# DLRM tower kernel: reordered step schedule, the one-hot and hi/lo split work divided into separate stages, merged id loads and later zeroing

A Trainium2 kernel in raw Bass, reviewed for correctness before it was run.

## The reference

~~~python
import numpy as np
import jax
import jax.numpy as jnp
def _softmax(x, axis=-1):
    return jax.nn.softmax(x, axis=axis)
def _gelu(x):
    return jax.nn.gelu(x, approximate=True)
def _silu(x):
    return jax.nn.silu(x)
def _sigmoid(x):
    return jax.nn.sigmoid(x)
def _layernorm(x, axis=-1, eps=1e-05):
    m = jnp.mean(x, axis=axis, keepdims=True)
    v = jnp.var(x, axis=axis, keepdims=True)
    return (x - m) / jnp.sqrt(v + eps)
def _scatter_add(tgt, idx, src, axis=0):
    return tgt.at[idx].add(src)
def _segment_sum(src, seg, n):
    return jax.ops.segment_sum(src, seg, n)
kernel_name = 'mk_dlrm_tower_d1_rec_r8_f451dc'
def setup_inputs(seed: int=0):
    np.random.seed(seed)
    _w = jnp.asarray
    def _rec_inputs():
        import jax
        import jax.numpy as jnp
        _tk = jax.random.key(seed)
        dense_ctx = jax.random.normal(jax.random.fold_in(_tk, 190), (512, 16), jnp.float32)
        ids = jnp.stack([jax.random.randint(jax.random.fold_in(_tk, 200 + f), (512,), 0, v, jnp.int32) for f, v in enumerate([1000, 1250, 1000, 1250, 125000, 1250, 1250, 12500, 12500, 1000, 12500, 1000, 1250, 1250, 1000, 1250, 12500, 1250, 12500, 12500, 1250, 1000, 1250, 1250, 1000, 12500, 1000])], axis=1)
        tbl_0 = 0.05 * jax.random.normal(jax.random.fold_in(_tk, 500 + 0), (1000, 128), jnp.float32)
        tbl_1 = 0.05 * jax.random.normal(jax.random.fold_in(_tk, 500 + 1), (1250, 128), jnp.float32)
        tbl_2 = 0.05 * jax.random.normal(jax.random.fold_in(_tk, 500 + 2), (1000, 128), jnp.float32)
        tbl_3 = 0.05 * jax.random.normal(jax.random.fold_in(_tk, 500 + 3), (1250, 128), jnp.float32)
        tbl_4 = 0.05 * jax.random.normal(jax.random.fold_in(_tk, 500 + 4), (125000, 128), jnp.float32)
        tbl_5 = 0.05 * jax.random.normal(jax.random.fold_in(_tk, 500 + 5), (1250, 128), jnp.float32)
        tbl_6 = 0.05 * jax.random.normal(jax.random.fold_in(_tk, 500 + 6), (1250, 128), jnp.float32)
        tbl_7 = 0.05 * jax.random.normal(jax.random.fold_in(_tk, 500 + 7), (12500, 128), jnp.float32)
        tbl_8 = 0.05 * jax.random.normal(jax.random.fold_in(_tk, 500 + 8), (12500, 128), jnp.float32)
        tbl_9 = 0.05 * jax.random.normal(jax.random.fold_in(_tk, 500 + 9), (1000, 128), jnp.float32)
        tbl_10 = 0.05 * jax.random.normal(jax.random.fold_in(_tk, 500 + 10), (12500, 128), jnp.float32)
        tbl_11 = 0.05 * jax.random.normal(jax.random.fold_in(_tk, 500 + 11), (1000, 128), jnp.float32)
        tbl_12 = 0.05 * jax.random.normal(jax.random.fold_in(_tk, 500 + 12), (1250, 128), jnp.float32)
        tbl_13 = 0.05 * jax.random.normal(jax.random.fold_in(_tk, 500 + 13), (1250, 128), jnp.float32)
        tbl_14 = 0.05 * jax.random.normal(jax.random.fold_in(_tk, 500 + 14), (1000, 128), jnp.float32)
        tbl_15 = 0.05 * jax.random.normal(jax.random.fold_in(_tk, 500 + 15), (1250, 128), jnp.float32)
        tbl_16 = 0.05 * jax.random.normal(jax.random.fold_in(_tk, 500 + 16), (12500, 128), jnp.float32)
        tbl_17 = 0.05 * jax.random.normal(jax.random.fold_in(_tk, 500 + 17), (1250, 128), jnp.float32)
        tbl_18 = 0.05 * jax.random.normal(jax.random.fold_in(_tk, 500 + 18), (12500, 128), jnp.float32)
        tbl_19 = 0.05 * jax.random.normal(jax.random.fold_in(_tk, 500 + 19), (12500, 128), jnp.float32)
        tbl_20 = 0.05 * jax.random.normal(jax.random.fold_in(_tk, 500 + 20), (1250, 128), jnp.float32)
        tbl_21 = 0.05 * jax.random.normal(jax.random.fold_in(_tk, 500 + 21), (1000, 128), jnp.float32)
        tbl_22 = 0.05 * jax.random.normal(jax.random.fold_in(_tk, 500 + 22), (1250, 128), jnp.float32)
        tbl_23 = 0.05 * jax.random.normal(jax.random.fold_in(_tk, 500 + 23), (1250, 128), jnp.float32)
        tbl_24 = 0.05 * jax.random.normal(jax.random.fold_in(_tk, 500 + 24), (1000, 128), jnp.float32)
        tbl_25 = 0.05 * jax.random.normal(jax.random.fold_in(_tk, 500 + 25), (12500, 128), jnp.float32)
        tbl_26 = 0.05 * jax.random.normal(jax.random.fold_in(_tk, 500 + 26), (1000, 128), jnp.float32)
        _rk = jax.random.fold_in(_tk, 7)
        W_top1 = 0.0521996 * jax.random.normal(jax.random.fold_in(_tk, 801), (367, 512), jnp.float32)
        W_top2 = 0.0441942 * jax.random.normal(jax.random.fold_in(_tk, 802), (512, 256), jnp.float32)
        W_top3 = 0.0625 * jax.random.normal(jax.random.fold_in(_tk, 803), (256, 1), jnp.float32)
        b_top1 = jnp.zeros((512,), jnp.float32)
        b_top2 = jnp.zeros((256,), jnp.float32)
        return (dense_ctx, ids, tbl_0, tbl_1, tbl_2, tbl_3, tbl_4, tbl_5, tbl_6, tbl_7, tbl_8, tbl_9, tbl_10, tbl_11, tbl_12, tbl_13, tbl_14, tbl_15, tbl_16, tbl_17, tbl_18, tbl_19, tbl_20, tbl_21, tbl_22, tbl_23, tbl_24, tbl_25, tbl_26, W_top1, b_top1, W_top2, b_top2, W_top3)
    dense_ctx, ids, tbl_0, tbl_1, tbl_2, tbl_3, tbl_4, tbl_5, tbl_6, tbl_7, tbl_8, tbl_9, tbl_10, tbl_11, tbl_12, tbl_13, tbl_14, tbl_15, tbl_16, tbl_17, tbl_18, tbl_19, tbl_20, tbl_21, tbl_22, tbl_23, tbl_24, tbl_25, tbl_26, W_top1, b_top1, W_top2, b_top2, W_top3 = _rec_inputs()
    def _L0_rec_setup():
        import jax, jax.numpy as jnp
        import numpy as np
        NUM_FEAS = 27
        key = jax.random.key(seed)
        inputs = jax.random.normal(key, (4096, NUM_FEAS, 128), dtype=jnp.float32)
        return {'inputs': inputs}
    _L0_rec_all = _L0_rec_setup()
    _L0_rec_in = {k: v for k, v in _L0_rec_all.items() if k in ()}
    del _L0_rec_all
    return {'dense_ctx': dense_ctx, 'ids': ids, 'tbl_0': tbl_0, 'tbl_1': tbl_1, 'tbl_2': tbl_2, 'tbl_3': tbl_3, 'tbl_4': tbl_4, 'tbl_5': tbl_5, 'tbl_6': tbl_6, 'tbl_7': tbl_7, 'tbl_8': tbl_8, 'tbl_9': tbl_9, 'tbl_10': tbl_10, 'tbl_11': tbl_11, 'tbl_12': tbl_12, 'tbl_13': tbl_13, 'tbl_14': tbl_14, 'tbl_15': tbl_15, 'tbl_16': tbl_16, 'tbl_17': tbl_17, 'tbl_18': tbl_18, 'tbl_19': tbl_19, 'tbl_20': tbl_20, 'tbl_21': tbl_21, 'tbl_22': tbl_22, 'tbl_23': tbl_23, 'tbl_24': tbl_24, 'tbl_25': tbl_25, 'tbl_26': tbl_26, 'W_top1': W_top1, 'b_top1': b_top1, 'W_top2': W_top2, 'b_top2': b_top2, 'W_top3': W_top3}
def reference(dense_ctx, ids, tbl_0, tbl_1, tbl_2, tbl_3, tbl_4, tbl_5, tbl_6, tbl_7, tbl_8, tbl_9, tbl_10, tbl_11, tbl_12, tbl_13, tbl_14, tbl_15, tbl_16, tbl_17, tbl_18, tbl_19, tbl_20, tbl_21, tbl_22, tbl_23, tbl_24, tbl_25, tbl_26, W_top1, b_top1, W_top2, b_top2, W_top3):
    import jax
    import jax.numpy as jnp
    def _L0_rec_ref(inputs):
        import jax, jax.numpy as jnp
        import numpy as np
        NUM_FEAS = 27
        n = inputs.shape[1]
        dot = jnp.einsum('bnd,bmd->bnm', inputs, inputs)
        iu, ju = jnp.triu_indices(n, k=1)
        return dot[:, iu, ju]
    e = jnp.stack([tbl_0[ids[:, 0]], tbl_1[ids[:, 1]], tbl_2[ids[:, 2]], tbl_3[ids[:, 3]], tbl_4[ids[:, 4]], tbl_5[ids[:, 5]], tbl_6[ids[:, 6]], tbl_7[ids[:, 7]], tbl_8[ids[:, 8]], tbl_9[ids[:, 9]], tbl_10[ids[:, 10]], tbl_11[ids[:, 11]], tbl_12[ids[:, 12]], tbl_13[ids[:, 13]], tbl_14[ids[:, 14]], tbl_15[ids[:, 15]], tbl_16[ids[:, 16]], tbl_17[ids[:, 17]], tbl_18[ids[:, 18]], tbl_19[ids[:, 19]], tbl_20[ids[:, 20]], tbl_21[ids[:, 21]], tbl_22[ids[:, 22]], tbl_23[ids[:, 23]], tbl_24[ids[:, 24]], tbl_25[ids[:, 25]], tbl_26[ids[:, 26]]], axis=1)
    z = _L0_rec_ref(e)
    z = z.reshape(z.shape[0], -1)
    h = jnp.concatenate([z, dense_ctx], axis=1)
    h = jnp.maximum(h @ W_top1 + b_top1, 0.0)
    h = jnp.maximum(h @ W_top2 + b_top2, 0.0)
    y = h @ W_top3
    return y
_drawn_inputs = setup_inputs
def setup_inputs(seed=0):
    import zlib
    import numpy as np
    out = dict(_drawn_inputs(seed))
    spreads = {'b_top1': (0.0, 0.1), 'b_top2': (0.0, 0.1)}
    factors = {}
    for name, (base, spread) in spreads.items():
        noise = np.random.default_rng([zlib.crc32(name.encode()), seed]).standard_normal(out[name].shape)
        drawn = base * np.exp(spread * noise) if base else spread * noise
        out[name] = jnp.asarray(drawn.astype(out[name].dtype))
    for name, factor in factors.items():
        out[name] = (out[name] * factor).astype(out[name].dtype)
    return out
~~~

## The kernel before

This version passed the check below.

~~~python
import concourse.bass as bass
from concourse import mybir
from contextlib import ExitStack
FP32 = mybir.dt.float32
FP32R = mybir.dt.float32r
INT32 = mybir.dt.int32
ALU = mybir.AluOpType
ACT = mybir.ActivationFunctionType
P = 128
B = 512
D = 128
F = 27
FP = 32
NCTX = 16
NPAIR = F * (F - 1) // 2
H1, H2 = 512, 256
J1, J2 = H1 // P, H2 // P
CH = B // P
NS = 4
NQ = P // NS
GB = 4
GF = 4
N_PICK = 9
PICK_LOW = 5
SPLIT = 15
TABLE_ROWS = 1250
RING = 10
ACT_HOT = 2
KT = 3
LOW = range(1, SPLIT)
HIGH = range(SPLIT, F)
LOW_STEPS = (len(LOW) + 3) // 4
HIGH_ROWS = [SPLIT + KT * g + KT - 1 for g in range(4)]
def high_place(n):
    return divmod(n - SPLIT, KT)
def low_place(n):
    return (n - 1) % 4, (n - 1) // 4
def pack_free_rows():
    free = [[32 - HIGH_ROWS[g], 32 * g + HIGH_ROWS[g], t] for g in range(4) for t in range(KT)]
    slots = {}
    for n in reversed(LOW):
        room = min((f for f in free if f[0] >= n), key=lambda f: f[0])
        slots[n] = (room[1], room[2])
        room[0] -= n
        room[1] += n
    ctx, row = [], 0
    for room in sorted(free, key=lambda f: -f[0]):
        k = min(room[0], NCTX - row)
        if k > 0:
            ctx.append((row, k, room[1], room[2]))
            row += k
    return slots, ctx
LOW_AT, CTX_AT = pack_free_rows()
def plan_features(rows):
    order = sorted(range(F), key=lambda f: (rows[f], f))
    picked, gathered = sorted(order[:N_PICK]), sorted(order[N_PICK:])
    n_low = SPLIT - PICK_LOW
    return picked[:PICK_LOW] + gathered[:n_low] + gathered[n_low:] + picked[PICK_LOW:]
PICK_POS = list(range(PICK_LOW)) + list(range(F - N_PICK + PICK_LOW, F))
GATHER_POS = range(PICK_LOW, F - N_PICK + PICK_LOW)
LOW_GROUPS = [range(a, min(a + GF, SPLIT)) for a in range(PICK_LOW, SPLIT, GF)]
GROUPS = LOW_GROUPS + [range(a, min(a + GF, GATHER_POS[-1] + 1)) for a in range(SPLIT, GATHER_POS[-1] + 1, GF)]
LATE = range(SPLIT, GATHER_POS[-1] + 1)
class GramStep:
    def __init__(self, chunk, q0, nq, parts):
        self.chunk, self.q0, self.nq, self.parts = chunk, q0, nq, parts
        self.n0 = 1 if "low" in parts else SPLIT
        self.n1 = F if "high" in parts else SPLIT
        self.per_bank = nq // GB
        self.width = NS * (self.n1 - self.n0)
STEPS = [("pick", i) for i in range(7)]
STEPS += [("turn", 0, k) for k in range(len(GROUPS))]
STEPS += [("pick", i) for i in range(7, N_PICK)]
GRAMS = []
for c in range(CH):
    nlow = len(LOW_GROUPS)
    if c < CH - 1:
        first, second = GramStep(c, 0, NQ // 2, ("low", "high")), GramStep(c, NQ // 2, NQ // 2, ("low", "high"))
        between = [("turn", 1, k) for k in range(3)] if c == 0 else [("layer1", c - 1)]
        after = [("turn", 1, k) for k in range(3, len(GROUPS))] if c == 0 else [("layer2", c - 1)] + [
            ("turn", c + 1, k) for k in range(len(GROUPS) if c + 1 < CH - 1 else nlow)] + [("layer3", c - 1)]
    else:
        first, second = GramStep(c, 0, NQ, ("low",)), GramStep(c, 0, NQ, ("high",))
        between = [("layer1", c - 1), ("turn", c, nlow), ("layer2", c - 1)] + [
            ("turn", c, k) for k in range(nlow + 1, len(GROUPS))] + [("layer3", c - 1)]
        after = [("layer1", c), ("layer2", c), ("layer3", c)]
    STEPS += [("gram", len(GRAMS))] + between + [("gram", len(GRAMS) + 1)] + after
    GRAMS += [first, second]
FILLS = [s for s in STEPS if s[0] in ("pick", "turn")]
def fill_evicted(fill):
    kind = FILLS[fill][0]
    return kind, sum(1 for s in FILLS[:fill + 1] if s[0] == kind)
def turns_evicted(chunk, k):
    return 1 + [s for s in FILLS if s[0] == "turn"].index(("turn", chunk, k))
def build(nc, ids, ids_t, tables, feature, ctx_t, w1, b1, w2, b2, w3, out):
    with ExitStack() as stack:
        def sbuf(name, shape, dt=FP32):
            return stack.enter_context(nc.sbuf_tensor(name, shape, dt))
        def psum(name, shape):
            return stack.enter_context(nc.psum_tensor(name, shape, FP32))
        def sem(name):
            return stack.enter_context(nc.semaphore(name))
        picked = [tables[feature[pos]] for pos in PICK_POS]
        blocks = [-(-t.shape[0] // P) for t in picked]
        parts = [t.shape[0] // b for t, b in zip(picked, blocks)]
        assert all(p * b == t.shape[0] for p, b, t in zip(parts, blocks, picked))
        first_block = [sum(blocks[:i]) for i in range(N_PICK + 1)]
        max_blocks = max(blocks)
        spread = P - 16
        idx = sbuf("idx", [P, CH, F], INT32)
        ids_all = sbuf("ids_all", [P, N_PICK, B], INT32)
        row_of = {b: sbuf(f"row_of_{b}", [P, b]) for b in sorted(set(blocks))}
        minus_row = {b: sbuf(f"minus_row_{b}", [P, b]) for b in sorted(set(blocks))}
        table = sbuf("table", [P, 2, max_blocks, D])
        table_hi = sbuf("table_hi", [P, 2, max_blocks, D], FP32R)
        table_lo = sbuf("table_lo", [P, 2, max_blocks, D], FP32R)
        hot = sbuf("hot", [P, RING, B], FP32R)
        distance = sbuf("distance", [P, B])
        ident = sbuf("ident", [P, P])
        rows = sbuf("rows", [P, CH, len(GATHER_POS), D])
        emb = sbuf("emb", [P, CH, NQ, NS, FP])
        z = sbuf("z", [P, KT, B])
        z_low = sbuf("z_low", [P, LOW_STEPS, B])
        w1s = sbuf("w1s", [P, KT, H1])
        w2s = sbuf("w2s", [P, J1, H2])
        w3s = sbuf("w3s", [P, J2])
        b1s = sbuf("b1s", [P, J1])
        b2s = sbuf("b2s", [P, J2])
        h1 = sbuf("h1", [P, 2, J1, P])
        h2 = sbuf("h2", [P, 2, J2, P])
        y = sbuf("y", [1, B])
        turn_bank = [psum(f"turn_bank_{i}", [P, GF, P]) for i in range(2)]
        gram = psum("gram", [P, GB, 512])
        p1 = psum("p1", [P, J1, P])
        p2 = psum("p2", [P, 512])
        ids_in = sem("ids_in")
        ids_all_in = [sem(f"ids_all_in_{i}") for i in range(N_PICK)]
        table_in = [sem(f"table_in_{i}") for i in range(2)]
        gathered = [[sem(f"gathered_{c}_{k}") for k in range(len(GROUPS))] for c in range(CH)]
        rows_numbered = sem("rows_numbered")
        rows_negated = sem("rows_negated")
        ident_zeroed = sem("ident_zeroed")
        ident_made = sem("ident_made")
        emb_zeroed = sem("emb_zeroed")
        z_zeroed = sem("z_zeroed")
        hi_written = sem("hi_written")
        lo_written = sem("lo_written")
        hot_dve = sem("hot_dve")
        hot_act = sem("hot_act")
        distance_written = sem("distance_written")
        hot_used = sem("hot_used")
        weights_in = sem("weights_in")
        turned = sem("turned")
        emb_act = sem("emb_act")
        emb_dve = sem("emb_dve")
        gram_done = sem("gram_done")
        z_dve = sem("z_dve")
        z_act = sem("z_act")
        low_moved = [sem(f"low_moved_{c}") for c in range(CH)]
        l1_done = sem("l1_done")
        h1_written = sem("h1_written")
        l2_done = sem("l2_done")
        h2_written = sem("h2_written")
        l3_done = sem("l3_done")
        y_written = sem("y_written")
        out_stored = sem("out_stored")
        n_weight_dmas = 5 + len(CTX_AT)
        block = stack.enter_context(nc.Block())
        def act_blocks(i):
            return range(blocks[i] - ACT_HOT, blocks[i])
        def hot_slot(i, k):
            return (first_block[i] + k) % RING
        def evict_gram(copy, step, s):
            w, n = step.width, step.per_bank
            src = gram[32 * s:32 * s + 32, :, 0:n * w].rearrange("p k (q s n) -> p k q s n", q=n, s=NS)[:, :, :, s, :]
            col = step.chunk * P + s * NQ + step.q0
            for g in range(4):
                if "low" in step.parts:
                    first = 1 + g - step.n0
                    steps = len(range(1 + g, SPLIT, 4))
                    dst = z_low[32 * g:32 * g + SPLIT - 1, 0:steps, col:col + step.nq]
                    last = copy(dst.rearrange("p t (k q) -> p k q t", k=GB),
                                src[0:SPLIT - 1, :, :, first:first + 4 * steps - 3:4])
                if "high" in step.parts:
                    first = SPLIT + KT * g - step.n0
                    dst = z[32 * g:32 * g + HIGH_ROWS[g], :, col:col + step.nq]
                    last = copy(dst.rearrange("p t (k q) -> p k q t", k=GB),
                                src[0:HIGH_ROWS[g], :, :, first:first + KT])
            return last
        @block.sync
        def _(sp):
            def load_table(i):
                if i >= 2:
                    sp.wait_ge(lo_written, i - 1)
                view = picked[i].rearrange("(p b) d -> p b d", b=blocks[i])
                for a, e in ((0, spread), (spread, parts[i])):
                    sp.dma_start(table[a:e, i % 2, 0:blocks[i], :], view[a:e, :, :]).then_inc(table_in[i % 2], 16)
            sp.dma_start(idx[:, :, :], ids.rearrange("(c p) f -> p c f", p=P)).then_inc(ids_in, 16)
            for i in range(N_PICK):
                load_table(i)
            sp.dma_start(w1s[:, :, :], w1).then_inc(weights_in, 16)
            sp.dma_start(w2s[:, :, :], w2.rearrange("(t p) n -> p t n", p=P)).then_inc(weights_in, 16)
            sp.dma_start(w3s[:, :], w3).then_inc(weights_in, 16)
            sp.dma_start(b1s[:, :], b1).then_inc(weights_in, 16)
            sp.dma_start(b2s[:, :], b2).then_inc(weights_in, 16)
            sp.wait_ge(z_zeroed, 1)
            for row, k, part, t in CTX_AT:
                sp.dma_start(z[part:part + k, t, :], ctx_t[row:row + k, :]).then_inc(weights_in, 16)
            for i, step in enumerate(GRAMS):
                if "low" not in step.parts or (i + 1 < len(GRAMS) and GRAMS[i + 1].chunk == step.chunk
                                               and "low" in GRAMS[i + 1].parts):
                    continue
                sp.wait_ge(z_dve, i + 1)
                sp.wait_ge(z_act, i + 1)
                cols = slice(step.chunk * P, (step.chunk + 1) * P)
                for n in LOW:
                    g, t = low_place(n)
                    part, kt = LOW_AT[n]
                    sp.dma_start(z[part:part + n, kt, cols], z_low[32 * g:32 * g + n, t, cols]).then_inc(
                        low_moved[step.chunk], 16)
            sp.wait_ge(y_written, CH)
            sp.dma_start(out, y[:, :]).then_inc(out_stored, 16)
            sp.wait_ge(out_stored, 16)
        @block.gpsimd
        def _(pool):
            for b in row_of:
                nc.gpsimd.iota(row_of[b][:, :], pattern=[[1, b]], base=0, channel_multiplier=b,
                               allow_small_or_imprecise_dtypes=True).then_inc(rows_numbered, 1)
            nc.gpsimd.memset(ident[:, :], 0.0).then_inc(ident_zeroed, 1)
            pool.wait_ge(ident_zeroed, 1)
            nc.gpsimd.affine_select(out=ident[:, :], in_=ident[:, :], compare_op=ALU.not_equal, fill=1.0,
                                    base=0, pattern=[[-1, P]], channel_multiplier=1).then_inc(ident_made, 1)
            pool.wait_ge(ids_in, 16)
            for c in range(CH):
                for k, group in enumerate(GROUPS):
                    for pos in group:
                        f = feature[pos]
                        pool.indirect_dma_start(
                            out=rows[:, c, pos - PICK_LOW, :], out_offset=None, in_=tables[f][:, :],
                            in_offset=bass.IndirectOffsetOnAxis(ap=idx[:, c, f:f + 1], axis=0),
                        ).then_inc(gathered[c][k], 16)
        @block.vector
        def _(dve):
            def prepare(i):
                dve.wait_ge(ids_all_in[i], 16)
                n = parts[i]
                for k in range(blocks[i]):
                    if k in act_blocks(i):
                        continue
                    if first_block[i] + k >= RING:
                        dve.wait_ge(hot_used, first_block[i] + k - RING + 1)
                    nc.vector.tensor_scalar(hot[0:n, hot_slot(i, k), :], ids_all[0:n, i, :],
                                            row_of[blocks[i]][0:n, k:k + 1], None, ALU.is_equal).then_inc(hot_dve, 1)
                dve.wait_ge(hi_written, i + 1)
                if i >= 2:
                    dve.wait_ge(hot_used, first_block[i - 1])
                nc.vector.tensor_tensor(table_lo[0:n, i % 2, 0:blocks[i], :], table[0:n, i % 2, 0:blocks[i], :],
                                        table_hi[0:n, i % 2, 0:blocks[i], :].bitcast(FP32),
                                        ALU.subtract).then_inc(lo_written, 1)
            dve.wait_ge(rows_numbered, len(row_of))
            for b in row_of:
                nc.vector.tensor_scalar(minus_row[b][:, :], row_of[b][:, :], -1.0, None,
                                        ALU.mult).then_inc(rows_negated, 1)
            prepare(0)
            nc.vector.memset(z[:, :, :], 0.0).then_inc(z_zeroed, 1)
            nc.vector.memset(emb[:, :, :, :, F:FP].rearrange("p c q s f -> p (c q s) f"), 0.0).then_inc(emb_zeroed, 1)
            nc.vector.memset(emb[:, CH - 1, :, :, LATE[0]:LATE[-1] + 1].rearrange("p q s f -> p (q s) f"),
                             0.0).then_inc(emb_zeroed, 1)
            for step in STEPS:
                if step[0] == "pick" and step[1] + 1 < N_PICK:
                    prepare(step[1] + 1)
                elif step[0] == "turn":
                    _, c, k = step
                    group = GROUPS[k]
                    fill = FILLS.index(step)
                    dve.wait_ge(turned, turns_evicted(c, k))
                    if c == CH - 1 and group[0] >= SPLIT:
                        dve.wait_ge(gram_done, len(GRAMS) - 1)
                    nc.vector.tensor_copy(
                        emb[:, c, :, :, group[0]:group[-1] + 1],
                        turn_bank[fill % 2][:, 0:len(group), :].rearrange("p f (s q) -> p q s f", s=NS),
                    ).then_inc(emb_dve, 1)
                elif step[0] == "gram":
                    if step[1] == 0:
                        dve.wait_ge(z_zeroed, 1)
                    dve.wait_ge(gram_done, step[1] + 1)
                    evict_gram(nc.vector.tensor_copy, GRAMS[step[1]], 0)
                    evict_gram(nc.vector.tensor_copy, GRAMS[step[1]], 1).then_inc(z_dve, 1)
        @block.scalar
        def _(act):
            def prepare(i):
                n = parts[i]
                act.wait_ge(table_in[i % 2], 32 * (i // 2 + 1))
                if i >= 2:
                    act.wait_ge(hot_used, first_block[i - 1])
                nc.scalar.copy(table_hi[0:n, i % 2, 0:blocks[i], :], table[0:n, i % 2, 0:blocks[i], :]).then_inc(
                    hi_written, 1)
                act.wait_ge(ids_all_in[i], 16)
                for k in act_blocks(i):
                    made = ACT_HOT * i + k - act_blocks(i)[0]
                    if first_block[i] + k >= RING:
                        act.wait_ge(hot_used, first_block[i] + k - RING + 1)
                    if made >= 1:
                        act.wait_ge(hot_act, made)
                    nc.scalar.activation(distance[0:n, :], ids_all[0:n, i, :], ACT.Abs,
                                         bias=minus_row[blocks[i]][0:n, k:k + 1]).then_inc(distance_written, 1)
                    act.wait_ge(distance_written, made + 1)
                    nc.scalar.activation(hot[0:n, hot_slot(i, k), :], distance[0:n, :], ACT.Relu,
                                         bias=1.0, scale=-1.0).then_inc(hot_act, 1)
            for i, pos in enumerate(PICK_POS):
                f = feature[pos]
                act.dma_start(ids_all[:, i, :], ids_t[f:f + 1, :].to_broadcast([P, B])).then_inc(ids_all_in[i], 16)
            act.wait_ge(rows_negated, len(row_of))
            prepare(0)
            for step in STEPS:
                if step[0] == "pick":
                    i = step[1]
                    fill = FILLS.index(step)
                    if i + 1 < N_PICK:
                        prepare(i + 1)
                    act.wait_ge(hot_used, first_block[i + 1])
                    nc.scalar.copy(
                        emb[:, :, :, :, PICK_POS[i]],
                        turn_bank[fill % 2][:, :, :].rearrange("p c (s q) -> p c q s", s=NS)).then_inc(emb_act, 1)
                elif step[0] == "gram":
                    if step[1] == 0:
                        act.wait_ge(z_zeroed, 1)
                    act.wait_ge(gram_done, step[1] + 1)
                    evict_gram(nc.scalar.copy, GRAMS[step[1]], 2)
                    evict_gram(nc.scalar.copy, GRAMS[step[1]], 3).then_inc(z_act, 1)
                elif step[0] == "layer1":
                    c = step[1]
                    if c == 0:
                        act.wait_ge(weights_in, 16 * n_weight_dmas)
                    act.wait_ge(l1_done, c + 1)
                    for j in range(J1):
                        last = nc.scalar.activation(h1[:, c % 2, j, :], p1[:, j, :], ACT.Relu,
                                                    bias=b1s[:, j:j + 1])
                    last.then_inc(h1_written, 1)
                elif step[0] == "layer2":
                    c = step[1]
                    act.wait_ge(l2_done, c + 1)
                    for j in range(J2):
                        last = nc.scalar.activation(h2[:, c % 2, j, :], p2[:, j * P:(j + 1) * P], ACT.Relu,
                                                    bias=b2s[:, j:j + 1])
                    last.then_inc(h2_written, 1)
                elif step[0] == "layer3":
                    c = step[1]
                    act.wait_ge(l3_done, c + 1)
                    nc.scalar.copy(y[:, c * P:(c + 1) * P], p2[0:1, J2 * P:(J2 + 1) * P]).then_inc(y_written, 1)
        @block.tensor
        def _(pe):
            def wait_bank(fill):
                if fill >= 2:
                    kind, count = fill_evicted(fill - 2)
                    if kind == "pick":
                        pe.wait_ge(emb_act, count)
                    else:
                        pe.wait_ge(emb_dve, count)
            pe.wait_ge(ident_made, 1)
            for step in STEPS:
                if step[0] == "pick":
                    i = step[1]
                    fill = FILLS.index(step)
                    wait_bank(fill)
                    pe.wait_ge(lo_written, i + 1)
                    n = parts[i]
                    bank = turn_bank[fill % 2][:, :, :].rearrange("p c s -> p (c s)")
                    dve_blocks = blocks[i] - ACT_HOT
                    for k in range(blocks[i]):
                        if k in act_blocks(i):
                            pe.wait_ge(hot_act, ACT_HOT * i + k - dve_blocks + 1)
                        else:
                            pe.wait_ge(hot_dve, first_block[i] - ACT_HOT * i + k + 1)
                        nc.tensor.matmul(bank, table_hi[0:n, i % 2, k, :], hot[0:n, hot_slot(i, k), :],
                                         start=(k == 0), stop=False)
                        last = nc.tensor.matmul(bank, table_lo[0:n, i % 2, k, :], hot[0:n, hot_slot(i, k), :],
                                                start=False, stop=(k == blocks[i] - 1))
                        last.then_inc(hot_used, 1)
                elif step[0] == "turn":
                    _, c, k = step
                    group = GROUPS[k]
                    fill = FILLS.index(step)
                    wait_bank(fill)
                    pe.wait_ge(gathered[c][k], 16 * len(group))
                    for pos in group:
                        last = nc.tensor.transpose(turn_bank[fill % 2][:, pos - group[0], :],
                                                   rows[:, c, pos - PICK_LOW, :], ident[:, :])
                    last.then_inc(turned, 1)
                elif step[0] == "gram":
                    i = step[1]
                    g = GRAMS[i]
                    if i == 0:
                        pe.wait_ge(emb_zeroed, 2)
                        pe.wait_ge(emb_act, N_PICK)
                    else:
                        pe.wait_ge(z_dve, i)
                        pe.wait_ge(z_act, i)
                    groups_in = len(GROUPS) if "high" in g.parts else len(LOW_GROUPS)
                    pe.wait_ge(emb_dve, turns_evicted(g.chunk, groups_in - 1))
                    for k in range(GB):
                        for qq in range(g.per_bank):
                            q = g.q0 + k * g.per_bank + qq
                            last = nc.tensor.matmul(
                                gram[:, k, qq * g.width:(qq + 1) * g.width],
                                emb[:, g.chunk, q, :, :].rearrange("p s f -> p (s f)"),
                                emb[:, g.chunk, q, :, g.n0:g.n1], start=True, stop=True)
                    last.then_inc(gram_done, 1)
                elif step[0] == "layer1":
                    c = step[1]
                    if c == 0:
                        pe.wait_ge(weights_in, 16 * n_weight_dmas)
                    else:
                        pe.wait_ge(h1_written, c)
                    done = 1 + max(i for i, g in enumerate(GRAMS) if g.chunk == c)
                    pe.wait_ge(z_dve, done)
                    pe.wait_ge(z_act, done)
                    pe.wait_ge(low_moved[c], 16 * len(LOW))
                    for j in range(J1):
                        for t in range(KT):
                            last = nc.tensor.matmul(p1[:, j, :], w1s[:, t, j * P:(j + 1) * P],
                                                    z[:, t, c * P:(c + 1) * P], start=(t == 0), stop=(t == KT - 1))
                    last.then_inc(l1_done, 1)
                elif step[0] == "layer2":
                    c = step[1]
                    pe.wait_ge(h1_written, c + 1)
                    if c >= 1:
                        pe.wait_ge(y_written, c)
                    for j in range(J2):
                        for t in range(J1):
                            last = nc.tensor.matmul(p2[:, j * P:(j + 1) * P], w2s[:, t, j * P:(j + 1) * P],
                                                    h1[:, c % 2, t, :], start=(t == 0), stop=(t == J1 - 1))
                    last.then_inc(l2_done, 1)
                elif step[0] == "layer3":
                    c = step[1]
                    pe.wait_ge(h2_written, c + 1)
                    for t in range(J2):
                        last = nc.tensor.matmul(p2[0:1, J2 * P:(J2 + 1) * P], w3s[:, t:t + 1],
                                                h2[:, c % 2, t, :], start=(t == 0), stop=(t == J2 - 1))
                    last.then_inc(l3_done, 1)
def kernel(**inputs):
    import numpy as _np
    import concourse.bacc as _bacc
    from concourse import mybir as _mybir
    from concourse.bass_utils import run_bass_kernel_spmd as _run
    nc = _bacc.Bacc("TRN2", target_bir_lowering=False, num_devices=1)
    arrays = {}
    def dram(name, a):
        a = _np.ascontiguousarray(a)
        arrays[f"in_{name}_dram"] = a
        return nc.dram_tensor(f"in_{name}_dram", a.shape, _mybir.dt.from_np(a.dtype), kind="ExternalInput").ap()
    ids = dram("ids", inputs["ids"])
    ids_t = dram("ids_t", _np.asarray(inputs["ids"]).T)
    tables = [dram(f"tbl_{f}", inputs[f"tbl_{f}"]) for f in range(F)]
    feature = plan_features([t.shape[0] for t in tables])
    ctx_t = dram("ctx_t", _np.asarray(inputs["dense_ctx"]).T)
    w_top1 = _np.asarray(inputs["W_top1"])
    w1_rows = _np.zeros((P, KT, H1), w_top1.dtype)
    first_pair = [f * (F - 1) - f * (f - 1) // 2 - f - 1 for f in range(F)]
    for n in range(1, F):
        part, t = LOW_AT[n] if n < SPLIT else (32 * high_place(n)[0], high_place(n)[1])
        for m in range(n):
            a, b = sorted((feature[m], feature[n]))
            w1_rows[part + m, t] = w_top1[first_pair[a] + b]
    for row, k, part, t in CTX_AT:
        w1_rows[part:part + k, t] = w_top1[NPAIR + row:NPAIR + row + k]
    w1 = dram("W_top1", w1_rows)
    b1 = dram("b_top1", _np.asarray(inputs["b_top1"]).reshape(J1, P).T)
    w2 = dram("W_top2", inputs["W_top2"])
    b2 = dram("b_top2", _np.asarray(inputs["b_top2"]).reshape(J2, P).T)
    w3 = dram("W_top3", _np.asarray(inputs["W_top3"]).reshape(J2, P).T)
    out = nc.dram_tensor("out_0_dram", (1, B), FP32, kind="ExternalOutput").ap()
    build(nc, ids, ids_t, tables, feature, ctx_t, w1, b1, w2, b2, w3, out)
    r = _run(nc, [arrays], core_ids=[0])
    return _np.asarray(r.results[0]["out_0_dram"]).reshape(B, 1)
~~~

## The change

The change shortens the start of the kernel and fills the gaps around the Gram steps. The ids of the nine picked features are packed on the host into one row and broadcast by two DMAs on the sync queue, in place of nine on the scalar queue. Each `prepare` is divided into `make_hot` and a hi or lo split, so that a table is split two picks ahead while its one-hot blocks are made one pick ahead. The zeroing of `z` and `emb` moves from the start into the later picks, and `STEPS` becomes an explicit list with a new order of turns, Grams and layers.

~~~diff
--- before.py
+++ after.py
@@ -67,26 +67,18 @@
         self.n0 = 1 if "low" in parts else SPLIT
         self.n1 = F if "high" in parts else SPLIT
         self.per_bank = nq // GB
         self.width = NS * (self.n1 - self.n0)
-STEPS = [("pick", i) for i in range(7)]
-STEPS += [("turn", 0, k) for k in range(len(GROUPS))]
-STEPS += [("pick", i) for i in range(7, N_PICK)]
-GRAMS = []
-for c in range(CH):
-    nlow = len(LOW_GROUPS)
-    if c < CH - 1:
-        first, second = GramStep(c, 0, NQ // 2, ("low", "high")), GramStep(c, NQ // 2, NQ // 2, ("low", "high"))
-        between = [("turn", 1, k) for k in range(3)] if c == 0 else [("layer1", c - 1)]
-        after = [("turn", 1, k) for k in range(3, len(GROUPS))] if c == 0 else [("layer2", c - 1)] + [
-            ("turn", c + 1, k) for k in range(len(GROUPS) if c + 1 < CH - 1 else nlow)] + [("layer3", c - 1)]
-    else:
-        first, second = GramStep(c, 0, NQ, ("low",)), GramStep(c, 0, NQ, ("high",))
-        between = [("layer1", c - 1), ("turn", c, nlow), ("layer2", c - 1)] + [
-            ("turn", c, k) for k in range(nlow + 1, len(GROUPS))] + [("layer3", c - 1)]
-        after = [("layer1", c), ("layer2", c), ("layer3", c)]
-    STEPS += [("gram", len(GRAMS))] + between + [("gram", len(GRAMS) + 1)] + after
-    GRAMS += [first, second]
+GRAMS = [GramStep(c, b * NQ // 2, NQ // 2, ("low", "high")) for c in range(CH - 1) for b in range(2)]
+GRAMS += [GramStep(CH - 1, 0, NQ, ("low",)), GramStep(CH - 1, 0, NQ, ("high",))]
+N_LOW = len(LOW_GROUPS)
+def turns(chunk, first=0, end=len(GROUPS)):
+    return [("turn", chunk, k) for k in range(first, end)]
+STEPS = [("pick", i) for i in range(6)] + turns(0) + [("pick", i) for i in range(6, N_PICK)]
+STEPS += [("gram", 0)] + turns(1) + [("gram", 1), ("gram", 2), ("gram", 3)] + turns(2)
+STEPS += [("gram", 4), ("layer1", 0), ("layer2", 0), ("gram", 5), ("layer3", 0)] + turns(3, 0, N_LOW)
+STEPS += [("layer1", 1), ("gram", 6), ("layer2", 1), ("layer3", 1)] + turns(3, N_LOW)
+STEPS += [("gram", 7), ("layer1", 2), ("layer2", 2), ("layer3", 2), ("layer1", 3), ("layer2", 3), ("layer3", 3)]
 FILLS = [s for s in STEPS if s[0] in ("pick", "turn")]
 def fill_evicted(fill):
     kind = FILLS[fill][0]
     return kind, sum(1 for s in FILLS[:fill + 1] if s[0] == kind)
@@ -133,9 +125,10 @@
         gram = psum("gram", [P, GB, 512])
         p1 = psum("p1", [P, J1, P])
         p2 = psum("p2", [P, 512])
         ids_in = sem("ids_in")
-        ids_all_in = [sem(f"ids_all_in_{i}") for i in range(N_PICK)]
+        first_ids_in = sem("first_ids_in")
+        other_ids_in = sem("other_ids_in")
         table_in = [sem(f"table_in_{i}") for i in range(2)]
         gathered = [[sem(f"gathered_{c}_{k}") for k in range(len(GROUPS))] for c in range(CH)]
         rows_numbered = sem("rows_numbered")
         rows_negated = sem("rows_negated")
@@ -195,9 +188,13 @@
                 view = picked[i].rearrange("(p b) d -> p b d", b=blocks[i])
                 for a, e in ((0, spread), (spread, parts[i])):
                     sp.dma_start(table[a:e, i % 2, 0:blocks[i], :], view[a:e, :, :]).then_inc(table_in[i % 2], 16)
             sp.dma_start(idx[:, :, :], ids.rearrange("(c p) f -> p c f", p=P)).then_inc(ids_in, 16)
-            for i in range(N_PICK):
+            sp.dma_start(ids_all[:, 0, :], ids_t[0:1, 0:B].to_broadcast([P, B])).then_inc(first_ids_in, 16)
+            load_table(0)
+            sp.dma_start(ids_all[:, 1:N_PICK, :].rearrange("p i b -> p (i b)"),
+                         ids_t[0:1, B:N_PICK * B].to_broadcast([P, (N_PICK - 1) * B])).then_inc(other_ids_in, 16)
+            for i in range(1, N_PICK):
                 load_table(i)
             sp.dma_start(w1s[:, :, :], w1).then_inc(weights_in, 16)
             sp.dma_start(w2s[:, :, :], w2.rearrange("(t p) n -> p t n", p=P)).then_inc(weights_in, 16)
             sp.dma_start(w3s[:, :], w3).then_inc(weights_in, 16)
@@ -240,18 +237,20 @@
                             in_offset=bass.IndirectOffsetOnAxis(ap=idx[:, c, f:f + 1], axis=0),
                         ).then_inc(gathered[c][k], 16)
         @block.vector
         def _(dve):
-            def prepare(i):
-                dve.wait_ge(ids_all_in[i], 16)
+            def make_hot(i):
+                dve.wait_ge(other_ids_in if i else first_ids_in, 16)
                 n = parts[i]
                 for k in range(blocks[i]):
                     if k in act_blocks(i):
                         continue
                     if first_block[i] + k >= RING:
                         dve.wait_ge(hot_used, first_block[i] + k - RING + 1)
                     nc.vector.tensor_scalar(hot[0:n, hot_slot(i, k), :], ids_all[0:n, i, :],
                                             row_of[blocks[i]][0:n, k:k + 1], None, ALU.is_equal).then_inc(hot_dve, 1)
+            def split_low(i):
+                n = parts[i]
                 dve.wait_ge(hi_written, i + 1)
                 if i >= 2:
                     dve.wait_ge(hot_used, first_block[i - 1])
                 nc.vector.tensor_tensor(table_lo[0:n, i % 2, 0:blocks[i], :], table[0:n, i % 2, 0:blocks[i], :],
@@ -260,16 +259,25 @@
             dve.wait_ge(rows_numbered, len(row_of))
             for b in row_of:
                 nc.vector.tensor_scalar(minus_row[b][:, :], row_of[b][:, :], -1.0, None,
                                         ALU.mult).then_inc(rows_negated, 1)
-            prepare(0)
-            nc.vector.memset(z[:, :, :], 0.0).then_inc(z_zeroed, 1)
-            nc.vector.memset(emb[:, :, :, :, F:FP].rearrange("p c q s f -> p (c q s) f"), 0.0).then_inc(emb_zeroed, 1)
-            nc.vector.memset(emb[:, CH - 1, :, :, LATE[0]:LATE[-1] + 1].rearrange("p q s f -> p (q s) f"),
-                             0.0).then_inc(emb_zeroed, 1)
+            make_hot(0)
+            split_low(0)
+            split_low(1)
             for step in STEPS:
-                if step[0] == "pick" and step[1] + 1 < N_PICK:
-                    prepare(step[1] + 1)
+                if step[0] == "pick":
+                    i = step[1]
+                    if i + 1 < N_PICK:
+                        make_hot(i + 1)
+                    if i + 2 < N_PICK:
+                        split_low(i + 2)
+                    if i == N_PICK - 4:
+                        nc.vector.memset(z[:, :, :], 0.0).then_inc(z_zeroed, 1)
+                    if i == N_PICK - 2:
+                        nc.vector.memset(emb[:, :, :, :, F:FP].rearrange("p c q s f -> p (c q s) f"),
+                                         0.0).then_inc(emb_zeroed, 1)
+                        nc.vector.memset(emb[:, CH - 1, :, :, LATE[0]:LATE[-1] + 1].rearrange("p q s f -> p (q s) f"),
+                                         0.0).then_inc(emb_zeroed, 1)
                 elif step[0] == "turn":
                     _, c, k = step
                     group = GROUPS[k]
                     fill = FILLS.index(step)
@@ -287,16 +295,18 @@
                     evict_gram(nc.vector.tensor_copy, GRAMS[step[1]], 0)
                     evict_gram(nc.vector.tensor_copy, GRAMS[step[1]], 1).then_inc(z_dve, 1)
         @block.scalar
         def _(act):
-            def prepare(i):
+            def split_high(i):
                 n = parts[i]
                 act.wait_ge(table_in[i % 2], 32 * (i // 2 + 1))
                 if i >= 2:
                     act.wait_ge(hot_used, first_block[i - 1])
                 nc.scalar.copy(table_hi[0:n, i % 2, 0:blocks[i], :], table[0:n, i % 2, 0:blocks[i], :]).then_inc(
                     hi_written, 1)
-                act.wait_ge(ids_all_in[i], 16)
+            def make_hot(i):
+                n = parts[i]
+                act.wait_ge(other_ids_in if i else first_ids_in, 16)
                 for k in act_blocks(i):
                     made = ACT_HOT * i + k - act_blocks(i)[0]
                     if first_block[i] + k >= RING:
                         act.wait_ge(hot_used, first_block[i] + k - RING + 1)
@@ -306,23 +316,24 @@
                                          bias=minus_row[blocks[i]][0:n, k:k + 1]).then_inc(distance_written, 1)
                     act.wait_ge(distance_written, made + 1)
                     nc.scalar.activation(hot[0:n, hot_slot(i, k), :], distance[0:n, :], ACT.Relu,
                                          bias=1.0, scale=-1.0).then_inc(hot_act, 1)
-            for i, pos in enumerate(PICK_POS):
-                f = feature[pos]
-                act.dma_start(ids_all[:, i, :], ids_t[f:f + 1, :].to_broadcast([P, B])).then_inc(ids_all_in[i], 16)
             act.wait_ge(rows_negated, len(row_of))
-            prepare(0)
+            split_high(0)
+            make_hot(0)
+            split_high(1)
             for step in STEPS:
                 if step[0] == "pick":
                     i = step[1]
                     fill = FILLS.index(step)
                     if i + 1 < N_PICK:
-                        prepare(i + 1)
+                        make_hot(i + 1)
                     act.wait_ge(hot_used, first_block[i + 1])
                     nc.scalar.copy(
                         emb[:, :, :, :, PICK_POS[i]],
                         turn_bank[fill % 2][:, :, :].rearrange("p c (s q) -> p c q s", s=NS)).then_inc(emb_act, 1)
+                    if i + 2 < N_PICK:
+                        split_high(i + 2)
                 elif step[0] == "gram":
                     if step[1] == 0:
                         act.wait_ge(z_zeroed, 1)
                     act.wait_ge(gram_done, step[1] + 1)
@@ -449,11 +460,11 @@
         a = _np.ascontiguousarray(a)
         arrays[f"in_{name}_dram"] = a
         return nc.dram_tensor(f"in_{name}_dram", a.shape, _mybir.dt.from_np(a.dtype), kind="ExternalInput").ap()
     ids = dram("ids", inputs["ids"])
-    ids_t = dram("ids_t", _np.asarray(inputs["ids"]).T)
     tables = [dram(f"tbl_{f}", inputs[f"tbl_{f}"]) for f in range(F)]
     feature = plan_features([t.shape[0] for t in tables])
+    ids_t = dram("ids_t", _np.asarray(inputs["ids"]).T[[feature[pos] for pos in PICK_POS]].reshape(1, N_PICK * B))
     ctx_t = dram("ctx_t", _np.asarray(inputs["dense_ctx"]).T)
     w_top1 = _np.asarray(inputs["W_top1"])
     w1_rows = _np.zeros((P, KT, H1), w_top1.dtype)
     first_pair = [f * (F - 1) - f * (f - 1) // 2 - f - 1 for f in range(F)]
~~~

## The check

The check is the build for the chip, then a run in the instruction-level simulator with its race detector on. The run must end, and the outputs must be finite and agree with the reference within bounds. The ways it can end:

A. it passes
B. a data race: two accesses to the same memory (SBUF, PSUM or DRAM) that nothing orders, a PSUM bank conflict among them
C. a semaphore race: a wait that different increments can meet, or an increment or clear that is not ordered with a wait and can change what the wait sees
D. deadlock or hang: instructions wait on each other for ever, whether the build finds the cycle, the simulator stops, or the run times out
E. NaN or inf turns up in an output or on the way
F. wrong values: finite, but they differ from the reference by more than the check allows
G. a read of memory that was never written or still holds another tile's data, or an access out of bounds
H. the build refuses the kernel: no space, an operand or instruction that the hardware rules do not allow, or a check of the builder such as low-precision accumulation
I. the chip stops the program with an error

## The review, before the run

**Table buffers (most rearranged).** Blocks are [8,10,8,8,8,8,8,8,8], so `first_block` is 0, 8, 18, 26, …, 74.
- At pick i, ACT runs `split_high(i+2)` and DVE runs `split_low(i+2)`. Both wait `hot_used >= first_block[i+1]`, which means PE has finished pick i, the last reader of that parity of `table_hi` and `table_lo`.
- DVE's own read of the old `table_hi` is covered too, because PE's pick i waited `lo_written >= i+1`.
- A reload of `table` waits `lo_written >= i-1`. The lo split itself waits `hi_written`, so both readers are done.
- `table_in[0]` reaches 160 over five loads and `table_in[1]` reaches 128 over four. The waits `32 * (i // 2 + 1)` need both DMAs of each load, and no later load on that semaphore starts before the wait has passed.

**Deadlock in the picks.**
- DVE starts with `make_hot(0)`, `split_low(0)`, `split_low(1)`. ACT supplies `hi_written` 2 from `split_high(1)`, whose load has no `lo_written` wait.
- At pick i, DVE blocks in `split_low(i+2)` until PE finishes pick i. PE needs only `make_hot(i)` and `split_low(i)`, both earlier in DVE order.
- The tightest ring case is `make_hot(1)`. Its ACT blocks 16 and 17 wait `hot_used` 7 and 8, and pick 0 gives 8.
- `split_high(7)` at pick 5 needs load 7, hence `lo_written >= 6`, given at DVE's pick 3. Load 8 needs 7, given at pick 4. SP therefore reaches `wait_ge(z_zeroed, 1)`, and DVE reaches that memset at pick 5 without needing SP beyond load 7.

**One-hot ring.** The indices and the `hot_dve`/`hot_act` counts are unchanged, and each engine still makes blocks in order. `distance` is still guarded by `hot_act` and `distance_written`.

**Turn banks.** Fills are picks 0–5 as 0–5, turns(0) as 6–10, picks 6–8 as 11–13, then turns 14–28. `wait_bank` derives its counts from `FILLS`: fill 6 waits `emb_act` 5, fill 11 waits `emb_dve` 4, fill 13 waits `emb_act` 7, and fill 14 waits `emb_act` 8. All are reachable.

**Moved memsets.**
- `z` is zeroed at pick 5. SP's context DMAs, DVE's first Gram eviction and ACT's first Gram eviction all wait `z_zeroed`.
- The `emb` memsets run at pick 7 and cover columns 27–31, plus columns 15–22 of chunk 3. Earlier writes touch only chunk 0 columns 5–22 and the pick columns 0–4 and 23–26, so nothing valid is erased.
- Interleaved disjoint writes by ACT and DVE were already unordered in the passing version.
- PE's first Gram waits `emb_zeroed` 2 and `emb_act` 9. The late turns of chunk 3 still wait `gram_done >= 7`, after Gram 6 has read the zeros.

**Gram and layer order.**
- Gram i waits `z_dve` and `z_act` at i, plus all turns its chunk needs. PE, DVE and ACT walk the same list.
- `p1` is reused after `h1_written`. `p2` is reused after `h2_written` and `y_written`. The parities of `h1` and `h2` are protected by ACT's earlier `l2_done` and `l3_done` waits.
- Layer1 waits for both Grams of its chunk and for `low_moved[c]`. SP moves chunks at z counts 2, 4, 6 and 7.
- The new `GRAMS` list equals the old one: q0 of 0 and 16, then low and high for chunk 3. Widths fit a bank (416, 448 and 384 of 512), which the Trainium skill's PSUM page requires.

**Ids.** The host gathers rows `feature[pos] for pos in PICK_POS` after `feature` exists and reshapes to (1, 4608), so slice i matches `ids_all[:, i, :]`. The destination merges to [128, 4096] and the source broadcast matches it. Each new semaphore has one DMA and one threshold, 16.

**Build and numerics.** Neither SBUF nor PSUM grows, there are fewer semaphores, and no use of `ids_all_in` or `prepare` remains. The arithmetic is unchanged.

**Least trusted place.** The two-ahead splits deserve the least trust, because their waits sit between ring waits on three engines. The counts above close it.

Chances: A 93%, B 2%, C 1%, D 2%, E 0.3%, F 0.7%, G 0.5%, H 0.4%, I 0.1%.
Forecast: A

## The result

The version passed the check.

## Why

The kernel before passed; so did this version. No run with a single piece left out is shown, so the slips below are read from the code and marked not run.

**Two-ahead splits.** A split for table j overwrites the half that pick j-2 used.
- On ACT, `split_high(i + 2)` stands after `act.wait_ge(hot_used, first_block[i + 1])` and the eviction copy. The split's own `act.wait_ge(hot_used, first_block[i - 1])` evaluates to the same number.
- On DVE, `split_low` waits for `hi_written`, which ACT raises only after that wait, and then repeats the `hot_used` wait. PE's last read of the half is therefore ordered twice.
- The raw table is reloaded only after `sp.wait_ge(lo_written, i - 1)`, which follows both readers.

**No cycle in the picks.**
- In code order DVE runs `make_hot(i + 1)` and then `split_low(i + 2)`, which waits for pick i on PE.
- Pick i needs DVE's and ACT's `make_hot(i)`, done one pick earlier, and `split_low(i)`, done two picks earlier or in the prologue.
- Its bank needs an eviction two fills back, and the order of `STEPS` puts that eviction earlier on its engine.
- Slip (not run): splitting three ahead and placing it before `make_hot(i + 1)`. DVE would wait for pick i+1, which needs the one-hot blocks that DVE makes only afterwards.

**Late zeroing of `emb`.**
- The memsets stand at DVE's pick 7, after the chunk 0 turns, which follow pick 5.
- `emb_dve` at 5 therefore no longer implies that they ran. `emb_act` at 9 does not imply it either, because DVE makes pick 8's one-hot blocks before the memsets.
- The line that holds is `pe.wait_ge(emb_zeroed, 2)`. Without it the first Gram could read columns 27–31 before they are written (not run).

**Late zeroing of `z`.**
- SP's `sp.wait_ge(z_zeroed, 1)` stands after all nine table loads. DVE reaches the `z` memset at pick 5 and needs loads only up to 7.
- Slip (not run): that wait before the load loop. SP would wait for a memset that stands in DVE order after `split_low(1)`. That split needs load 1, which SP would not yet have issued.

**Ids.**
- Two DMAs, two semaphores, one threshold each: `other_ids_in if i else first_ids_in`.
- Slip (not run): one semaphore for both. The Trainium skill's DMA page says that two DMAs in flight on one semaphore can fill each other's counts, so a wait for 16 would not prove that the first had landed.
- The host line indexes by `feature[pos] for pos in PICK_POS` and stands below the line that makes `feature`. Slice i is therefore the ids of pick i.

**Order of steps.**
- `fill_evicted` and `turns_evicted` are recomputed from `FILLS`, so the bank waits follow the new list: fill 11 waits `emb_dve` 4, and fill 13 waits `emb_act` 7.
- Layer 1 waits both Grams of its chunk and `low_moved[c]`, which SP raises from z counts 2, 4, 6 and 7.
- `h1` parity holds because ACT's layer 2 of chunk c-2 precedes layer 1 of chunk c in the list.

**Not settled.** The result is one pass with no error figures and no timings. It does not show how far the outputs were from the bound, whether the start became shorter, or which of the doubled waits matter.

## On a chip

Speed and the rounding of the `FP32R` copies on silicon stay open; nothing shown measures either. DVE and ACT empty the same `gram` banks from different 32-partition quadrants, which the Trainium skill's PSUM page reports as clean on trn2, but this kernel's own run on a chip is not shown.

## The review in hindsight

The forecast of A was right. The deciding step was the table-buffer trace: both splits at pick i wait for `first_block[i+1]`, and a reload waits for `lo_written`. With it came the check that SP reaches `wait_ge(z_zeroed, 1)` because DVE's pick 5 needs loads only up to 7.

Two places were thinner than they should have been. "PE needs only `make_hot(i)` and `split_low(i)`, both earlier in DVE order" leaves out ACT's two blocks of each pick and the `wait_bank` eviction, which the review treats only under Turn banks. Both do hold: ACT makes those blocks at its previous pick or in the prologue, and the eviction is two fills back.

On the moved memsets it cites the right wait, "PE's first Gram waits `emb_zeroed` 2 and `emb_act` 9". It does not say that the move made the first half of it indispensable: in the new DVE order the chunk 0 turns come before the memsets.

## What to carry to other kernels

When an initialising write moves later in an engine's program, list which waits used to imply it by program order and check that each later reader and writer of those bytes is still ordered after it, as `emb_zeroed` and `z_zeroed` do here. When double-buffered work is pulled further ahead, write down for each step which earlier step frees the half, and check that the freeing step needs nothing that stands after the wait on any engine. Deriving the bank-wait counts from the step list, as `FILLS` does, lets the order change without recounting those by hand; whether each wait can still be met has to be checked again. Give DMAs that can be in flight together separate semaphores, or wait for the sum of all of them.
